# A change to a kernel

A Trainium2 kernel in raw Bass. Each change is traced through the code before it is run; then its result is given, and at the end why.

## The inputs

The reference program's inputs, by name, type and shape:

~~~text
x: float32 [3125, 256]
src: int32 [50000]
dst: int32 [50000]
edge_type_20: int32 [50000]
edge_type_8: int32 [50000]
edge_weight1: float32 [50000, 1]
node_type_4: int32 [3125]
L0_gnn_weight: float32 [20, 256, 256]
L1_gnn_W: float32 [256, 256]
L1_gnn_M: float32 [256, 256]
L2_gnn_k_linears: float32 [4, 256, 256]
L2_gnn_q_linears: float32 [4, 256, 256]
L2_gnn_v_linears: float32 [4, 256, 256]
L2_gnn_a_linears: float32 [4, 256, 256]
L2_gnn_relation_att: float32 [8, 4, 64, 64]
L2_gnn_relation_msg: float32 [8, 4, 64, 64]
L2_gnn_relation_pri: float32 [8, 4]
L2_gnn_skip: float32 [4]
L3_gnn_W: float32 [2, 256, 256]
L3_gnn_b: float32 [2, 256]
L3_gnn_resW: float32 [256, 256]
L3_gnn_resb: float32 [256]
~~~

## The kernel

This version passes the check below. Parts that the changes do not touch are left out, as marked.

~~~python
from contextlib import ExitStack
import concourse.bass as bass
from concourse import mybir
F32 = mybir.dt.float32
I32 = mybir.dt.int32
BF16 = mybir.dt.bfloat16
ALU = mybir.AluOpType
ACT = mybir.ActivationFunctionType
AX = mybir.AxisListType
P = 128
NODES = 3125
EDGES = 50000
D = 256
HEADS = 4
DK = D // HEADS
RELS20 = 20
RELS8 = 8
NTYPES = 4
SQRT_DK = 8.0
EPS = 1e-5
NT = -(-NODES // P)
LAST = NODES - (NT - 1) * P
# ... lines 23 to 32 stand in the diff
NO_DST = 255.0
BIG = 3.0e38
class Named:
    pass
def window(buf, t, lo=0, hi=None):
    hi = buf.shape[2] if hi is None else hi
    return buf[:, bass.ds(t, 1), lo:hi].rearrange("p a b -> p (a b)")
def sems(ctx, nc, stage, *names):
    return [ctx.enter_context(nc.semaphore(f"{stage}_{n}")) for n in names]
def bank(m, b, lo, hi):
    return m.ps[:, b, lo:hi]
def constants(nc, m):
    with ExitStack() as ctx:
        made, used = sems(ctx, nc, "const", "made", "used")
        block = ctx.enter_context(nc.Block())
        @block.gpsimd
        def _(pool):
            nc.gpsimd.iota(m.iota_i[:, :], [[1, P]], base=0, channel_multiplier=0).then_inc(made, 1)
            nc.gpsimd.iota(m.iota_p[:, :], [[1, 1]], base=0, channel_multiplier=1).then_inc(made, 1)
        @block.vector
        def _(dve):
            dve.wait_ge(made, 2)
            nc.vector.tensor_copy(m.cols[:, :], m.iota_i[:, :]).then_inc(used, 1)
            nc.vector.tensor_copy(m.rowid[:, :], m.iota_p[:, :]).then_inc(used, 1)
            nc.vector.memset(m.ones[:, :], 1.0).then_inc(used, 1)
            nc.vector.memset(m.eps[:, :], EPS).then_inc(used, 1)
            dve.wait_ge(used, 2)
            nc.vector.tensor_scalar(m.ident[:, :], m.cols[:, :], m.rowid[:, :], None, ALU.is_equal)
            nc.vector.tensor_scalar(m.lower[:, :], m.cols[:, :], m.rowid[:, :], None, ALU.is_gt)
def sort_and_relation_table(nc, m, a):
    with ExitStack() as ctx:
        def sb(name, shape, dt=F32):
            return ctx.enter_context(nc.sbuf_tensor(name, shape, dt))
# ... lines 66 to 71 left out
        onehot = sb("onehot", [EP, NT, EJ], BF16)
# ... lines 73 to 78 left out
        rec = sb("rec", [EP, EJ, REC])
        pos = sb("pos", [EP, EJ])
        slots = sb("slots", [EP, 2, 8], I32)
        rows = sb("rows", [EP, 2, 8, REC])
        w20 = sb("w20", [P, 2, RELS20 * D])
        xs = sb("xs0", [P, 2, D])
        xt = sb("xt0", [P, 2, 2, P])
        half = RELS20 * D // 2
        tb = sb("tb0", [P, 2, half])
        (inputs, edges_in, x_in, x_zero, w_in, blank, chain, sums_ready, totals, sorted_, staged,
         xs_ready, turned, xt_ready, product, evac_dve, evac_act, edge_ids, records_in) = sems(
            ctx, nc, "sort", "inputs", "edges_in", "x_in", "x_zero", "w_in", "blank", "chain", "sums_ready",
            "totals", "sorted", "staged", "xs_ready", "turned", "xt_ready", "product", "evac_dve",
            "evac_act", "edge_ids", "records_in")
        scattered = sems(ctx, nc, "sort", "scattered0", "scattered1")
        stored = sems(ctx, nc, "sort", "stored0", "stored1")
        block = ctx.enter_context(nc.Block())
        GROUPS = RELS20 * D // 512
        HG = GROUPS // 2
        table = m.table20.rearrange("(n r) d -> n (r d)", r=RELS20)
        SG = 8
        NG = EJ // SG
        @block.sync
        def _(sp):
            ev = lambda v: v.rearrange("(p j) -> p j", p=EP)
            sp.dma_start(dst_i[:, :], ev(a.dst)).then_inc(edges_in, 16)
            sp.wait_ge(x_zero, 1)
            sp.dma_start(m.x[:, 0:NT - 1, :], a.x[0:(NT - 1) * P, :].rearrange("(t p) d -> p t d", p=P)).then_inc(x_in, 16)
            sp.dma_start(m.x[0:LAST, NT - 1, :], a.x[(NT - 1) * P:NODES, :]).then_inc(x_in, 16)
            for r in range(RELS20):
                sp.dma_start(w20[:, :, r * D:(r + 1) * D], a.w20[r].rearrange("(k p) d -> p k d", p=P)).then_inc(w_in, 16)
            sp.dma_start(src_i[:, :], ev(a.src)).then_inc(inputs, 16)
# ... lines 111 to 187 left out
        def _(dve):
            steps = [0]
            def step(ins):
                steps[0] += 1
                ins.then_inc(chain, 1)
                dve.wait_ge(chain, steps[0])
# ... lines 194 to 246 left out
            def stage(g, b, first):
# ... lines 248 to 252 left out
            def node_tile(t, first):
                dve.wait_ge(turned, t + 1)
                nc.vector.tensor_copy(xt[:, 0, :, :], bank(m, 6, 0, D).rearrange("p (k n) -> p k n", k=2)).then_inc(xt_ready, 1)
                for g in range(0, GROUPS, 2):
                    if not first:
                        dve.wait_ge(stored[g // HG], t * 16)
                    dve.wait_ge(product, t * GROUPS + g + 1)
                    nc.vector.tensor_copy(tb[:, g // HG, (g % HG) * 512:(g % HG + 1) * 512],
                                          bank(m, g % 6, 0, 512)).then_inc(evac_dve, 1)
            stage(0, 0, True)
            stage(1, 1, True)
            node_tile(0, True)
            with dve.Fori(1, NT, 1) as t:
                for b in (0, 1):
                    stage(t * 2 + b, b, False)
                node_tile(t, False)
    with ExitStack() as ctx:
        back, = sems(ctx, nc, "sorted", "records_back")
        block = ctx.enter_context(nc.Block())
        @block.sync
        def _(sp):
            sp.dma_start(m.rec[:, :, :], m.records.rearrange("(p t) f -> p t f", p=P)).then_inc(back, 16)
# ... lines 275 to 565 stand in the diff
        block = ctx.enter_context(nc.Block())
        @block.vector
        def _(dve):
            steps = [0]
            def step(ins):
                steps[0] += 1
                ins.then_inc(chain, 1)
                dve.wait_ge(chain, steps[0])
# ... lines 574 to 586 left out
        def _(act):
            act.wait_ge(stats_ready, 1)
            nc.scalar.activation(m.std[:, :], m.mv[:, :, 1], ACT.Sqrt, bias=m.eps[:, :], scale=1.0).then_inc(root_ready, 1)
def dense_pair(nc, m, stage, src, w_left, w_right, table, left_scale, left_keep, right_keep, right_bias):
    with ExitStack() as ctx:
        def sb(name, shape, dt=F32):
            return ctx.enter_context(nc.sbuf_tensor(f"{stage}_{name}", shape, dt))
# ... lines 594 to 597 left out
        weights_in, xs_ready, turned, xt_ready, product, tb_ready, kept = sems(
            ctx, nc, stage, "weights_in", "xs_ready", "turned", "xt_ready", "product", "tb_ready", "kept")
        stored = [sems(ctx, nc, stage, f"stored{b}")[0] for b in (0, 1)]
        block = ctx.enter_context(nc.Block())
# ... lines 602 to 689 left out
def attention_tables(nc, m, a):
    with ExitStack() as ctx:
        def sb(name, shape, dt=F32):
            return ctx.enter_context(nc.sbuf_tensor(name, shape, dt))
# ... lines 694 to 707 left out
        stored = sems(ctx, nc, "att", "stored_k", "stored_v")
        block = ctx.enter_context(nc.Block())
# ... lines 710 to 801 left out
            def step(ins):
                steps[0] += 1
                ins.then_inc(chain, 1)
                dve.wait_ge(chain, steps[0])
# ... lines 806 to 833 left out
def attention_output(nc, m, a):
    with ExitStack() as ctx:
        def sb(name, shape, dt=F32):
            return ctx.enter_context(nc.sbuf_tensor(name, shape, dt))
# ... lines 838 to 846 left out
        weights_in, small_in, types_zero, chain, exp_ready, divided, xs_ready, turned, xt_ready, product, summed, own = sems(
            ctx, nc, "out", "weights_in", "small_in", "types_zero", "chain", "exp_ready", "divided", "xs_ready",
            "turned", "xt_ready", "product", "summed", "own")
        block = ctx.enter_context(nc.Block())
# ... lines 851 to 879 left out
        def _(act):
            act.wait_ge(small_in, 48)
            nc.scalar.activation(gate[:, :], skip[:, :], ACT.Exp, scale=-1.0).then_inc(exp_ready, 1)
            act.wait_ge(divided, 1)
            nc.scalar.activation(xs[:, 0, :], m.acc[:, 0, 0:D], ACT.Copy).then_inc(xs_ready, 1)
            with act.Fori(1, NT, 1) as t:
                act.wait_ge(turned, t)
                act.wait_ge(turned, 1)
                nc.scalar.activation(xs[:, 0, :], window(m.acc, t, 0, D), ACT.Copy).then_inc(xs_ready, 1)
        @block.vector
        def _(dve):
            steps = [0]
            def step(ins):
                steps[0] += 1
                ins.then_inc(chain, 1)
                dve.wait_ge(chain, steps[0])
# ... lines 896 to 905 left out
            for ty in range(NTYPES):
                ins = nc.vector.tensor_scalar(gates[:, ty, :], types_i[:, :], float(ty), skip[:, ty:ty + 1], ALU.is_equal, ALU.mult)
            step(ins)
            def tile(t, first):
# ... lines 910 to 914 left out
                for ty in range(NTYPES):
# ... lines 916 to 919 left out
                    ins = nc.vector.scalar_tensor_tensor(out, bank(m, 1 + ty // 2, (ty % 2) * D, (ty % 2 + 1) * D),
# ... lines 921 to 925 left out
def vector_block(nc, m, stage, body):
    with ExitStack() as ctx:
        chain, = sems(ctx, nc, stage, "chain")
        block = ctx.enter_context(nc.Block())
        @block.vector
        def _(dve):
            steps = [0]
            def step(ins):
                steps[0] += 1
                ins.then_inc(chain, 1)
                dve.wait_ge(chain, steps[0])
            body(step)
def four_graph_layers(nc, a, out):
    with ExitStack() as ctx:
        def sb(name, shape, dt=F32):
            return ctx.enter_context(nc.sbuf_tensor(name, shape, dt))
# ... lines 942 to 944 left out
        m.cols = sb("cols", [P, P])
        m.rowid = sb("rowid", [P, 1])
        m.ones = sb("ones", [P, P])
        m.eps = sb("eps", [P, 1])
        m.ident = sb("ident", [P, P])
        m.lower = sb("lower", [P, P])
        m.tile_ids = sb("tile_ids", [1, TILES])
        m.win = sb("win", [1, TILES], I32)
        m.x = sb("x", [P, NT, D])
        m.rec = sb("rec_all", [P, TILES, REC])
# ... lines 955 to 960 stand in the diff
        m.tick, m.sp_tick = sems(ctx, nc, "own", "tick", "sp_tick")
        constants(nc, m)
        with ExitStack() as c2:
            made, = sems(c2, nc, "ids", "made")
            ids_i = c2.enter_context(nc.sbuf_tensor("ids_i", [1, TILES], I32))
            block = c2.enter_context(nc.Block())
            @block.gpsimd
            def _(pool):
                nc.gpsimd.iota(ids_i[:, :], [[1, TILES]], base=0, channel_multiplier=0).then_inc(made, 1)
            @block.vector
            def _(dve):
                dve.wait_ge(made, 1)
# ... lines 973 to 982 stand in the diff
        m.rstd = sb("rstd", [P, NT])
        m.dis = sb("dis", [P, NT])
        m.q = sb("q", [P, NT, D])
# ... lines 986 to 997 stand in the diff
        vector_block(nc, m, "count", lambda step: step(nc.vector.memset(m.acc[:, :, D:ACCW], 0.0)))
        dense_pair(nc, m, "conv", m.x, a.m1, a.w1, m.table1, None, None, m.acc, None)
        aggregate_edges(nc, m, "conv_edges", m.table1, F_SRC, count=True)
        def after_conv(step):
            relu_add(step)
            step(nc.vector.tensor_scalar(m.dis[:, :], m.acc[:, :, D], 1.0, None, ALU.add))
        layer_norm(nc, m, "conv", after_conv, m.x)
        with ExitStack() as c2:
            rooted, = sems(c2, nc, "dis", "rooted")
            block = c2.enter_context(nc.Block())
            @block.scalar
            def _(act):
                nc.scalar.activation(m.std[:, :], m.dis[:, :], ACT.Sqrt).then_inc(rooted, 1)
            @block.vector
            def _(dve):
                nc.vector.memset(m.acc[:, :, :], 0.0)
                dve.wait_ge(rooted, 1)
                nc.vector.reciprocal(m.dis[:, :], m.std[:, :])
            @block.sync
            def _(sp):
                for k, v in enumerate((a.b[0], a.b[1], a.resb)):
                    sp.dma_start(m.bias[:, k, :], v.rearrange("(o n) -> o n", o=1).to_broadcast([P, D])).then_inc(m.bias_in, 16)
                sp.wait_ge(m.bias_in, 48)
# ... lines 1021 to 1030 left out
        def conv_out(step, into):
            for t in range(NT):
                ins = nc.vector.scalar_tensor_tensor(into[:, t, 0:D], m.acc[:, t, 0:D], m.dis[:, t:t + 1], m.q[:, t, :],
# ... lines 1034 to 1051 left out
            def _(sp):
                sp.dma_start(out[0:(NT - 1) * P, :].rearrange("(t p) d -> p t d", p=P), h[:, 0:NT - 1, :]).then_inc(stored, 16)
                sp.dma_start(out[(NT - 1) * P:NODES, :], h[0:LAST, NT - 1, :]).then_inc(stored, 16)
                sp.wait_ge(stored, 32)
# ... lines 1056 to 1076 left out
~~~

## The check

Each version is built for the chip and then run in the instruction-level simulator with its race detector on. The run must end, and the outputs must be finite and agree with the reference within bounds. A version can fail by a data race, a semaphore race, a deadlock, NaN or inf, wrong values, a read of memory that it has not written, or a refusal by the build. The simulator fills memory that was never written with NaN and refuses most reads of bytes that still belong to an earlier tile. The race detector takes semaphore waits and drains, with what follows from them, as order. Queue order serves between TensorE's matmuls and transposes, except in the row-tile case below; on another engine it does not order a compute instruction's write after an earlier compute instruction's read, whatever the distance. It also counts as data races, when nothing orders them, two engines on one PSUM bank and 32-partition quadrant, reads included; two matmuls from different row tiles of one tiling mode into one bank and quadrant; and two Pool instructions in which different Q7 cores both read or both write the same 16 partitions, the cores being counted from each operand's start partition. A wait on an engine's compute instruction covers its earlier compute instructions. Most reads of SBUF or PSUM bytes last written under another tensor's name are refused, padding included.

## Change 1, to the kernel above

~~~diff
--- before.py
+++ after.py
@@ -23,10 +23,11 @@
 ROWS = NT * P
 EP = 125
 EJ = EDGES // EP
-TILE_UNROLL = 8
-TILES = -(-((EDGES + NT * (P - 1)) // P) // TILE_UNROLL) * TILE_UNROLL
-CHUNK = TILE_UNROLL // 2
-GATHERS_PER_STAGE = 16 * (TILES // TILE_UNROLL)
+SLOTS = 16
+TILES = -(-((EDGES + NT * (P - 1)) // P) // SLOTS) * SLOTS
+CHUNK = 4
+CHUNKS = SLOTS // CHUNK
+GATHERS_PER_STAGE = 16 * (TILES // SLOTS)
 ACCW = D + HEADS
 REC = 8
 F_ROW20, F_SRC, F_ROW8, F_DST, F_WEIGHT = range(5)
@@ -275,291 +276,364 @@
             sp.wait_ge(back, 16)
 def fld_i(fld, k):
     return fld[:, k, :].bitcast(I32)
-def chunk_of_records(act, nc, m, t, par, field, free, c_free, ready):
-    act.wait_ge(free, c_free)
-    act.wait_ge(free, 1)
-    nc.scalar.activation(m.rows_i[:, par, :], m.rec[:, bass.ds(t, CHUNK), field], ACT.Copy)
-    nc.scalar.activation(m.chunk[:, par, :, :], m.rec[:, bass.ds(t, CHUNK), :], ACT.Copy).then_inc(ready, 1)
-def gather(pool, table, m, k, par, j, sem):
-    pool.indirect_dma_start(
-        out=m.g[:, k, 0:D], out_offset=None, in_=table,
-        in_offset=bass.IndirectOffsetOnAxis(ap=m.rows_i[:, par, j:j + 1], axis=0)).then_inc(sem, 16)
+def edge_buffers(ctx, nc, m, stage):
+    m.g = ctx.enter_context(nc.sbuf_tensor(f"{stage}_g", [P, SLOTS, ACCW], F32))
+    m.onehot = ctx.enter_context(nc.sbuf_tensor(f"{stage}_onehot", [P, SLOTS, P], F32))
+    m.dst_bc = ctx.enter_context(nc.sbuf_tensor(f"{stage}_dst_bc", [P, 2, CHUNK * P], F32))
+    before = m.gathers_before
+    m.gathers_before += GATHERS_PER_STAGE
+    return m.gathered, before
+def stage_records(act, nc, m, t, c, field, used, ready):
+    act.wait_ge(used, t + CHUNK)
+    act.wait_ge(used, 1)
+    nc.scalar.activation(m.rows_i[:, c, :], m.rec[:, bass.ds(t, CHUNK), field], ACT.Copy)
+    nc.scalar.activation(m.chunk[:, c, :, :], m.rec[:, bass.ds(t, CHUNK), :], ACT.Copy).then_inc(ready, 1)
+def gather_all(pool, m, table, staged, used):
+    with pool.Fori(0, TILES // SLOTS, 1) as turn:
+        i = turn * SLOTS
+        for k in range(SLOTS):
+            if k % CHUNK == 0:
+                pool.wait_ge(staged, turn * CHUNKS + k // CHUNK + 1)
+            pool.wait_ge(used, i + k + 1)
+            pool.sem_inc(m.tick, 1)
+            pool.indirect_dma_start(
+                out=m.g[:, k, 0:D], out_offset=None, in_=table,
+                in_offset=bass.IndirectOffsetOnAxis(ap=m.rows_i[:, k // CHUNK, k % CHUNK:k % CHUNK + 1], axis=0)
+            ).then_inc(m.gathered[k], 16)
+def windows_of(eng, m, t):
+    return [eng.value_load(m.win[0:1, bass.ds(t + j, 1)], min_val=0, max_val=NT - 1) for j in range(CHUNK)]
+def over_chunks(eng, step, lag):
+    total = TILES // CHUNK
+    assert lag <= CHUNKS
+    for s in range(CHUNKS):
+        step(s, s, lambda d: s - d >= 0)
+    with eng.Fori(1, total // CHUNKS, 1) as turn:
+        for c in range(CHUNKS):
+            step(turn * CHUNKS + c, c, lambda d: d >= 0)
+    for s in range(total, total + lag):
+        step(s, s % CHUNKS, lambda d: s - d < total)
 def aggregate_edges(nc, m, stage, table, field, weighted=False, count=False):
     width = D + 1 if count else D
-    with ExitStack() as ctx:
-        gathered, base = m.gathered, m.gathers_before
-        m.gathers_before += GATHERS_PER_STAGE
-        multiplied, onehot_ready, added, chunk_ready = sems(
-            ctx, nc, stage, "multiplied", "onehot_ready", "added", "chunk_ready")
+    BANKS = 8
+    with ExitStack() as ctx:
+        gathered, base = edge_buffers(ctx, nc, m, stage)
+        multiplied, onehot_ready, added, staged = sems(
+            ctx, nc, stage, "multiplied", "onehot_ready", "added", "staged")
         block = ctx.enter_context(nc.Block())
         @block.gpsimd
         def _(pool):
-            with pool.Fori(0, TILES // TILE_UNROLL, 1) as turn:
-                i = turn * TILE_UNROLL
-                for k in range(TILE_UNROLL):
-                    if k % CHUNK == 0:
-                        pool.wait_ge(chunk_ready, turn * 2 + k // CHUNK + 1)
-                    pool.wait_ge(multiplied, i + k + 1)
-                    pool.sem_inc(m.tick, 1)
-                    gather(pool, table, m, k, k // CHUNK, k % CHUNK, gathered[k])
+            gather_all(pool, m, table, staged, multiplied)
         @block.scalar
         def _(act):
-            with act.Fori(0, TILES // TILE_UNROLL, 1) as turn:
-                i = turn * TILE_UNROLL
-                for c in (0, 1):
-                    chunk_of_records(act, nc, m, i + c * CHUNK, c, field, multiplied, i + (c + 1) * CHUNK, chunk_ready)
+            with act.Fori(0, TILES // SLOTS, 1) as turn:
+                for c in range(CHUNKS):
+                    stage_records(act, nc, m, turn * SLOTS + c * CHUNK, c, field, multiplied, staged)
         @block.tensor
         def _(pe):
-            pe.sem_inc(multiplied, TILE_UNROLL)
-            with pe.Fori(0, TILES // TILE_UNROLL, 1) as turn:
-                i = turn * TILE_UNROLL
-                for k in range(TILE_UNROLL):
+            pe.sem_inc(multiplied, SLOTS)
+            with pe.Fori(0, TILES // SLOTS, 1) as turn:
+                i = turn * SLOTS
+                for k in range(SLOTS):
                     pe.wait_ge(gathered[k], base + turn * 16 + 16)
                     pe.wait_ge(added, i + k + 1)
                     pe.wait_ge(onehot_ready, i + k + 1)
-                    pe.matmul(bank(m, k, 0, width), m.onehot[:, k, :], m.g[:, k, 0:width],
+                    pe.matmul(bank(m, k % BANKS, 0, width), m.onehot[:, k, :], m.g[:, k, 0:width],
                               start=True, stop=True).then_inc(multiplied, 1)
         @block.vector
         def _(dve):
             if count:
-                nc.vector.memset(m.g[:, :, D:D + 1], 1.0).then_inc(added, TILE_UNROLL)
+                nc.vector.memset(m.g[:, :, D:D + 1], 1.0).then_inc(added, BANKS)
             else:
-                dve.sem_inc(added, TILE_UNROLL)
-            with dve.Fori(0, TILES // TILE_UNROLL, 1) as turn:
-                i = turn * TILE_UNROLL
-                for c in (0, 1):
-                    wins = [dve.value_load(m.win[0:1, bass.ds(i + (c * CHUNK + j), 1)], min_val=0, max_val=NT - 1)
-                            for j in range(CHUNK)]
-                    dve.wait_ge(chunk_ready, turn * 2 + c + 1)
-                    for j in range(CHUNK):
-                        k = c * CHUNK + j
-                        dve.wait_ge(multiplied, i + k + 1)
-                        rec = m.chunk[:, c, j, :]
-                        if weighted:
-                            nc.vector.tensor_scalar(m.onehot[:, k, :], m.cols[:, :], rec[:, F_DST:F_DST + 1],
-                                                    rec[:, F_WEIGHT:F_WEIGHT + 1], ALU.is_equal, ALU.mult).then_inc(onehot_ready, 1)
-                        else:
-                            nc.vector.tensor_scalar(m.onehot[:, k, :], m.cols[:, :], rec[:, F_DST:F_DST + 1], None,
-                                                    ALU.is_equal).then_inc(onehot_ready, 1)
-                    for j in range(CHUNK):
-                        k = c * CHUNK + j
-                        dve.wait_ge(multiplied, i + k + 1 + TILE_UNROLL)
-                        dve.wait_ge(added, i + k + TILE_UNROLL)
-                        acc = window(m.acc, wins[j], 0, width)
-                        nc.vector.tensor_tensor(acc, acc, bank(m, k, 0, width), ALU.add).then_inc(added, 1)
+                dve.sem_inc(added, BANKS)
+            def onehots(s, c):
+                dve.wait_ge(staged, s + 1)
+                for j in range(CHUNK):
+                    k = c * CHUNK + j
+                    dve.wait_ge(multiplied, s * CHUNK + j + 1)
+                    rec = m.chunk[:, c, j, :]
+                    if weighted:
+                        ins = nc.vector.tensor_scalar(m.onehot[:, k, :], m.cols[:, :], rec[:, F_DST:F_DST + 1],
+                                                      rec[:, F_WEIGHT:F_WEIGHT + 1], ALU.is_equal, ALU.mult)
+                    else:
+                        ins = nc.vector.tensor_scalar(m.onehot[:, k, :], m.cols[:, :], rec[:, F_DST:F_DST + 1], None,
+                                                      ALU.is_equal)
+                    ins.then_inc(onehot_ready, 1)
+            def add(s, c):
+                t = s * CHUNK
+                wins = windows_of(dve, m, t)
+                for j in range(CHUNK):
+                    dve.wait_ge(multiplied, t + j + 1 + SLOTS)
+                    dve.wait_ge(added, t + j + BANKS)
+                    acc = window(m.acc, wins[j], 0, width)
+                    nc.vector.tensor_tensor(acc, acc, bank(m, (c * CHUNK + j) % BANKS, 0, width), ALU.add).then_inc(added, 1)
+            def step(s, c, live):
+                if live(0):
+                    onehots(s, c)
+                if live(1):
+                    add(s - 1, (c - 1) % CHUNKS)
+            over_chunks(dve, step, 1)
+def destination_rows(nc, m):
+    with ExitStack() as ctx:
+        turned, copied, stored = sems(ctx, nc, "rows", "turned", "copied", "stored")
+        flat = ctx.enter_context(nc.sbuf_tensor("flat_rows", [P, 4, P], F32))
+        block = ctx.enter_context(nc.Block())
+        parts = [(b, min(P, TILES - b * P)) for b in range(-(-TILES // P))]
+        @block.tensor
+        def _(pe):
+            for b, n in parts:
+                mm = pe.transpose(m.ps[0:n, 0, b * P:(b + 1) * P], m.rec[:, b * P:b * P + n, F_DST], m.ident[:, :])
+            mm.then_inc(turned, 1)
+        @block.vector
+        def _(dve):
+            dve.wait_ge(turned, 1)
+            for b, n in parts:
+                ins = nc.vector.tensor_copy(flat[0:n, b, :], m.ps[0:n, 0, b * P:(b + 1) * P])
+            ins.then_inc(copied, 1)
+        @block.sync
+        def _(sp):
+            sp.wait_ge(copied, 1)
+            for b, n in parts:
+                sp.dma_start(m.dst_rows[b * P * P:(b * P + n) * P].rearrange("(t e) -> t e", e=P),
+                             flat[0:n, b, :]).then_inc(stored, 16)
+            sp.wait_ge(stored, 16 * len(parts))
+def spread_rows(sp, m, used, loaded):
+    with sp.Fori(0, TILES // (2 * CHUNK), 1) as pair:
+        for b in (0, 1):
+            sp.wait_ge(used, pair * 2 + b + 1)
+            sp.dma_start(m.dst_bc[:, b, :],
+                         m.dst_rows[bass.ds((pair * 2 + b) * (CHUNK * P), CHUNK * P)]
+                         .rearrange("(o n) -> o n", o=1).to_broadcast([P, CHUNK * P])).then_inc(loaded[b], 16)
 def attention_scores(nc, m):
-    R = 4
     with ExitStack() as ctx:
         def sb(name, shape, dt=F32):
             return ctx.enter_context(nc.sbuf_tensor(name, shape, dt))
-        onehot_t = sb("onehot_t", [P, R, P])
+        R = 2 * CHUNK
+        onehot_t = sb("onehot_t", [P, 2, CHUNK * P])
         off = sb("off", [P, R, P])
-        masked = sb("masked", [P, R, HEADS, P])
-        prod = sb("prod", [P, D])
-        sc = sb("sc", [P, R, HEADS])
-        tmax = sb("tmax", [P, HEADS])
-        gathered, base = m.gathered, m.gathers_before
-        m.gathers_before += GATHERS_PER_STAGE
-        (multiplied, onehot_ready, chunk_ready, turned, turned_copied, q_spread, scored, masked_ready,
-         masked_turned, maxed, own) = sems(
-            ctx, nc, "score", "multiplied", "onehot_ready", "chunk_ready", "turned", "turned_copied",
-            "q_spread", "scored", "masked_ready", "masked_turned", "maxed", "own")
+        masked = sb("masked", [P, CHUNK, HEADS, P])
+        prod = sb("prod", [P, 2, CHUNK, D])
+        sc = sb("sc", [P, 2, CHUNK * HEADS])
+        tmax = sb("tmax", [P, CHUNK, HEADS])
+        gathered, base = edge_buffers(ctx, nc, m, "score")
+        (staged, spread_ready, q_spread, scored, saved, multiplied, masked_ready, masked_turned, reduced, maxed,
+         zeroed) = sems(
+            ctx, nc, "score", "staged", "spread_ready", "q_spread", "scored", "saved", "multiplied",
+            "masked_ready", "masked_turned", "reduced", "maxed", "zeroed")
+        loaded = sems(ctx, nc, "score", "loaded0", "loaded1")
         block = ctx.enter_context(nc.Block())
+        @block.sync
+        def _(sp):
+            spread_rows(sp, m, spread_ready, loaded)
         @block.gpsimd
         def _(pool):
-            with pool.Fori(0, TILES // TILE_UNROLL, 1) as turn:
-                i = turn * TILE_UNROLL
-                for k in range(TILE_UNROLL):
-                    if k % CHUNK == 0:
-                        pool.wait_ge(chunk_ready, turn * 2 + k // CHUNK + 1)
-                    pool.wait_ge(scored, i + k + 1)
-                    pool.sem_inc(m.tick, 1)
-                    gather(pool, m.table8k, m, k, k // CHUNK, k % CHUNK, gathered[k])
+            gather_all(pool, m, m.table8k, staged, scored)
         @block.tensor
         def _(pe):
-            pe.wait_ge(own, 1)
-            def max_part(t, k):
-                pe.wait_ge(masked_ready, t + 1)
-                pe.wait_ge(maxed, t + 1)
-                for h in range(HEADS):
-                    mm = pe.transpose(bank(m, 4 + k % 4, h * P, (h + 1) * P), masked[:, k % R, h, :], m.ident[:, :])
-                mm.then_inc(masked_turned, 1)
-            with pe.Fori(0, TILES // TILE_UNROLL, 1) as turn:
-                i = turn * TILE_UNROLL
-                for c in (0, 1):
-                    wins = [pe.value_load(m.win[0:1, bass.ds(i + (c * CHUNK + j), 1)], min_val=0, max_val=NT - 1)
-                            for j in range(CHUNK)]
+            def step(s, c, live):
+                if live(0):
+                    wins = windows_of(pe, m, s * CHUNK)
+                    pe.wait_ge(spread_ready, s + 3)
                     for j in range(CHUNK):
-                        k = c * CHUNK + j
-                        pe.wait_ge(turned_copied, i + k + 1)
-                        pe.wait_ge(onehot_ready, i + k + 1)
-                        pe.transpose(bank(m, k % 2, 0, P), m.onehot[:, k, :], m.ident[:, :]).then_inc(turned, 1)
-                        pe.wait_ge(scored, i + k + 7)
-                        pe.wait_ge(turned_copied, i + k + 3)
-                        pe.matmul(bank(m, 2 + k % 2, 0, D), onehot_t[:, k % R, :], window(m.q, wins[j]),
+                        pe.wait_ge(multiplied, s * CHUNK + j + 1)
+                        pe.matmul(bank(m, j, 0, D), onehot_t[:, c % 2, j * P:(j + 1) * P], window(m.q, wins[j]),
                                   start=True, stop=True).then_inc(q_spread, 1)
+                if live(1):
                     for j in range(CHUNK):
-                        max_part(i + (c * CHUNK + j), c * CHUNK + j)
+                        pe.wait_ge(masked_ready, (s - 1) * CHUNK + j + 1)
+                        pe.wait_ge(reduced, (s - 1) * CHUNK + j + 1)
+                        for h in range(HEADS):
+                            mm = pe.transpose(bank(m, 4 + j, h * P, (h + 1) * P), masked[:, j, h, :], m.ident[:, :])
+                        mm.then_inc(masked_turned, 1)
+            over_chunks(pe, step, 1)
         @block.scalar
         def _(act):
-            act.wait_ge(own, 1)
-            with act.Fori(0, TILES // TILE_UNROLL, 1) as turn:
-                i = turn * TILE_UNROLL
-                for c in (0, 1):
-                    chunk_of_records(act, nc, m, i + c * CHUNK, c, F_ROW8, scored, i + (c + 1) * CHUNK, chunk_ready)
+            def step(s, c, live):
+                if live(-1):
+                    stage_records(act, nc, m, (s + 1) * CHUNK, (c + 1) % CHUNKS, F_ROW8, scored, staged)
+                if live(1):
+                    b, t = (c - 1) % 2, (s - 1) * CHUNK
+                    act.wait_ge(scored, t + CHUNK + SLOTS)
                     for j in range(CHUNK):
-                        k = c * CHUNK + j
-                        act.wait_ge(q_spread, i + k + 1)
-                        act.wait_ge(turned, i + k + 1)
-                        nc.scalar.activation(onehot_t[:, k % R, :], bank(m, k % 2, 0, P), ACT.Copy).then_inc(turned_copied, 1)
-                    for j in range(CHUNK):
-                        k = c * CHUNK + j
-                        act.wait_ge(masked_turned, i + k + 1)
-                        act.wait_ge(scored, i + k + 1 + TILE_UNROLL)
+                        act.wait_ge(masked_turned, t + j + 1)
                         for h in range(HEADS):
-                            ins = nc.scalar.activation(masked[:, k % R, h, :], off[:, k % R, :], ACT.Identity,
-                                                       bias=sc[:, k % R, h:h + 1], scale=1.0)
+                            ins = nc.scalar.activation(masked[:, j, h, :], off[:, b * CHUNK + j, :], ACT.Identity,
+                                                       bias=sc[:, b, j * HEADS + h:j * HEADS + h + 1], scale=1.0)
                         ins.then_inc(masked_ready, 1)
+            act.wait_ge(zeroed, 1)
+            stage_records(act, nc, m, 0, 0, F_ROW8, scored, staged)
+            over_chunks(act, step, 1)
         @block.vector
         def _(dve):
-            dve.sem_inc(scored, TILE_UNROLL)
-            dve.sem_inc(turned_copied, 2)
-            dve.sem_inc(q_spread, R)
-            dve.sem_inc(masked_turned, R)
-            dve.sem_inc(maxed, R)
-            nc.vector.memset(m.mx[:, :, :], -BIG).then_inc(own, 1)
-            with dve.Fori(0, TILES // TILE_UNROLL, 1) as turn:
-                i = turn * TILE_UNROLL
-                for c in (0, 1):
-                    wins = [dve.value_load(m.win[0:1, bass.ds(i + (c * CHUNK + j), 1)], min_val=0, max_val=NT - 1)
-                            for j in range(CHUNK)]
-                    dve.wait_ge(chunk_ready, turn * 2 + c + 1)
-                    for j in range(CHUNK):
-                        k = c * CHUNK + j
-                        dst = m.chunk[:, c, j, F_DST:F_DST + 1]
-                        nc.vector.tensor_scalar(m.onehot[:, k, :], m.cols[:, :], dst, None, ALU.is_equal).then_inc(onehot_ready, 1)
-                        nc.vector.tensor_scalar(off[:, k % R, :], m.cols[:, :], dst, -BIG, ALU.not_equal, ALU.mult)
-                    for j in range(CHUNK):
-                        k = c * CHUNK + j
-                        dve.wait_ge(gathered[k], base + turn * 16 + 16)
-                        dve.wait_ge(q_spread, i + k + 1 + R)
-                        nc.vector.tensor_tensor(prod[:, :], m.g[:, k, 0:D], bank(m, 2 + k % 2, 0, D), ALU.mult).then_inc(own, 1)
-                        dve.wait_ge(own, (i + k) * 2 + 2)
-                        nc.vector.tensor_reduce(sc[:, k % R, :], prod[:, :].rearrange("p (h d) -> p h d", h=HEADS),
-                                                AX.X, ALU.add).then_inc(scored, 1)
-                        dve.wait_ge(scored, i + k + 1 + TILE_UNROLL)
-                        nc.vector.tensor_copy(window(m.scores, i + k), sc[:, k % R, :]).then_inc(own, 1)
-                    for j in range(CHUNK):
-                        k = c * CHUNK + j
-                        dve.wait_ge(masked_turned, i + k + 1 + R)
-                        nc.vector.tensor_reduce(tmax[:, :], bank(m, 4 + k % 4, 0, 512).rearrange("p (h e) -> p h e", h=HEADS),
-                                                AX.X, ALU.max).then_inc(maxed, 1)
-                        dve.wait_ge(maxed, i + k + 1 + R)
-                        mx = window(m.mx, wins[j])
-                        nc.vector.tensor_tensor(mx, mx, tmax[:, :], ALU.max).then_inc(m.mx_written, 1)
-                        dve.wait_ge(m.mx_written, i + k + 1)
+            dve.sem_inc(scored, SLOTS)
+            dve.sem_inc(spread_ready, 2)
+            dve.sem_inc(multiplied, CHUNK)
+            dve.sem_inc(masked_turned, CHUNK)
+            dve.sem_inc(reduced, CHUNK)
+            nc.vector.memset(m.mx[:, :, :], -BIG).then_inc(zeroed, 1)
+            def masks(s, c):
+                b = c % 2
+                dve.wait_ge(q_spread, s * CHUNK - CHUNK) if not isinstance(s, int) else None
+                dve.wait_ge(loaded[b], (s - b) * 8 + 16)
+                nc.vector.tensor_scalar(onehot_t[:, b, :], m.dst_bc[:, b, :], m.rowid[:, :], None,
+                                        ALU.is_equal).then_inc(spread_ready, 1)
+                dve.wait_ge(staged, s + 1)
+                if not (isinstance(s, int) and s < 2):
+                    dve.wait_ge(masked_ready, (s - 1) * CHUNK)
+                for j in range(CHUNK):
+                    nc.vector.tensor_scalar(off[:, b * CHUNK + j, :], m.cols[:, :], m.chunk[:, c, j, F_DST:F_DST + 1],
+                                            -BIG, ALU.not_equal, ALU.mult)
+            def scores(s, c):
+                b, t = c % 2, s * CHUNK
+                for j in range(CHUNK):
+                    dve.wait_ge(gathered[c * CHUNK + j], base + (s - c) * (16 // CHUNKS) + 16)
+                    dve.wait_ge(q_spread, t + j + 1)
+                    nc.vector.tensor_tensor(prod[:, b, j, :], m.g[:, c * CHUNK + j, 0:D], bank(m, j, 0, D),
+                                            ALU.mult).then_inc(multiplied, 1)
+                dve.wait_ge(multiplied, t + 2 * CHUNK)
+                nc.vector.tensor_reduce(sc[:, b, :], prod[:, b, :, :].rearrange("p j (h d) -> p (j h) d", h=HEADS),
+                                        AX.X, ALU.add).then_inc(scored, CHUNK)
+                dve.wait_ge(scored, t + CHUNK + SLOTS)
+                nc.vector.tensor_copy(m.scores[:, bass.ds(t, CHUNK), :].rearrange("p t h -> p (t h)"), sc[:, b, :])
+            def maxima(s, c):
+                t = s * CHUNK
+                wins = windows_of(dve, m, t)
+                for j in range(CHUNK):
+                    dve.wait_ge(masked_turned, t + j + 1 + CHUNK)
+                    nc.vector.tensor_reduce(tmax[:, j, :], bank(m, 4 + j, 0, 512).rearrange("p (h e) -> p h e", h=HEADS),
+                                            AX.X, ALU.max).then_inc(reduced, 1)
+                for j in range(CHUNK):
+                    dve.wait_ge(reduced, t + CHUNK + CHUNK)
+                    if not (isinstance(s, int) and s == 0 and j == 0):
+                        dve.wait_ge(maxed, t + j)
+                    mx = window(m.mx, wins[j])
+                    nc.vector.tensor_tensor(mx, mx, tmax[:, j, :], ALU.max).then_inc(maxed, 1)
+            def step(s, c, live):
+                if live(0):
+                    masks(s, c)
+                if live(1):
+                    scores(s - 1, (c - 1) % CHUNKS)
+                if live(2):
+                    maxima(s - 2, (c - 2) % CHUNKS)
+            over_chunks(dve, step, 2)
 def attention_sum(nc, m):
-    R = 4
     with ExitStack() as ctx:
         def sb(name, shape, dt=F32):
             return ctx.enter_context(nc.sbuf_tensor(name, shape, dt))
-        onehot_t = sb("onehot_t2", [P, R, P])
-        diff = sb("diff", [P, R, HEADS])
+        R = 2 * CHUNK
+        onehot_t = sb("onehot_t2", [P, 2, CHUNK * P])
+        diff = sb("diff", [P, 2, CHUNK, HEADS])
         vx = sb("vx", [P, R, ACCW])
-        gathered, base = m.gathered, m.gathers_before
-        m.gathers_before += GATHERS_PER_STAGE
-        (multiplied, onehot_ready, chunk_ready, turned, turned_copied, max_spread, diff_ready, exp_ready,
-         weighted, added) = sems(
-            ctx, nc, "sum", "multiplied", "onehot_ready", "chunk_ready", "turned", "turned_copied",
-            "max_spread", "diff_ready", "exp_ready", "weighted", "added")
+        gathered, base = edge_buffers(ctx, nc, m, "sum")
+        (staged, spread_ready, onehot_ready, max_spread, diff_ready, exp_ready, by_act, by_dve, multiplied,
+         added) = sems(
+            ctx, nc, "sum", "staged", "spread_ready", "onehot_ready", "max_spread", "diff_ready", "exp_ready",
+            "by_act", "by_dve", "multiplied", "added")
+        loaded = sems(ctx, nc, "sum", "loaded0", "loaded1")
         block = ctx.enter_context(nc.Block())
+        DVE_HEADS, ACT_HEADS = (0, 1), (2, 3)
+        @block.sync
+        def _(sp):
+            spread_rows(sp, m, spread_ready, loaded)
         @block.gpsimd
         def _(pool):
-            with pool.Fori(0, TILES // TILE_UNROLL, 1) as turn:
-                i = turn * TILE_UNROLL
-                for k in range(TILE_UNROLL):
-                    if k % CHUNK == 0:
-                        pool.wait_ge(chunk_ready, turn * 2 + k // CHUNK + 1)
-                    pool.wait_ge(multiplied, i + k + 1)
-                    pool.sem_inc(m.tick, 1)
-                    gather(pool, m.table8v, m, k, k // CHUNK, k % CHUNK, gathered[k])
+            gather_all(pool, m, m.table8v, staged, multiplied)
         @block.tensor
         def _(pe):
-            pe.sem_inc(multiplied, TILE_UNROLL)
-            with pe.Fori(0, TILES // TILE_UNROLL, 1) as turn:
-                i = turn * TILE_UNROLL
-                for c in (0, 1):
-                    wins = [pe.value_load(m.win[0:1, bass.ds(i + (c * CHUNK + j), 1)], min_val=0, max_val=NT - 1)
-                            for j in range(CHUNK)]
+            def step(s, c, live):
+                if live(0):
+                    wins = windows_of(pe, m, s * CHUNK)
+                    pe.wait_ge(spread_ready, s + 3)
+                    pe.wait_ge(diff_ready, s + 1)
                     for j in range(CHUNK):
-                        k = c * CHUNK + j
-                        pe.wait_ge(turned_copied, i + k + 1)
-                        pe.wait_ge(onehot_ready, i + k + 1)
-                        pe.transpose(bank(m, k % 2, 0, P), m.onehot[:, k, :], m.ident[:, :]).then_inc(turned, 1)
-                        pe.wait_ge(diff_ready, i + k + 1)
-                        pe.wait_ge(turned_copied, i + k + 3)
-                        pe.matmul(bank(m, 2 + k % 2, 0, HEADS), onehot_t[:, k % R, :], window(m.mx, wins[j]),
-                                  start=True, stop=True).then_inc(max_spread, 1)
+                        mm = pe.matmul(bank(m, c % 2, j * HEADS, (j + 1) * HEADS), onehot_t[:, c % 2, j * P:(j + 1) * P],
+                                       window(m.mx, wins[j]), start=True, stop=True)
+                    mm.then_inc(max_spread, 1)
+                if live(2):
+                    t, cc = (s - 2) * CHUNK, (c - 2) % CHUNKS
                     for j in range(CHUNK):
-                        k = c * CHUNK + j
-                        pe.wait_ge(added, i + k + 1)
-                        pe.wait_ge(weighted, i + k + 1)
-                        pe.matmul(bank(m, 4 + k % 4, 0, ACCW), m.onehot[:, k, :], vx[:, k % R, :],
+                        pe.wait_ge(added, t + j + 1)
+                        pe.wait_ge(by_dve, t + j + 1)
+                        pe.wait_ge(by_act, t + j + 1)
+                        pe.matmul(bank(m, 4 + j, 0, ACCW), m.onehot[:, cc * CHUNK + j, :], vx[:, (cc % 2) * CHUNK + j, :],
                                   start=True, stop=True).then_inc(multiplied, 1)
+            over_chunks(pe, step, 2)
         @block.scalar
         def _(act):
-            with act.Fori(0, TILES // TILE_UNROLL, 1) as turn:
-                i = turn * TILE_UNROLL
-                for c in (0, 1):
-                    chunk_of_records(act, nc, m, i + c * CHUNK, c, F_ROW8, multiplied, i + (c + 1) * CHUNK, chunk_ready)
+            def step(s, c, live):
+                if live(-1):
+                    stage_records(act, nc, m, (s + 1) * CHUNK, (c + 1) % CHUNKS, F_ROW8, multiplied, staged)
+                if live(1):
+                    b = (c - 1) % 2
+                    act.wait_ge(multiplied, (s - 1) * CHUNK + CHUNK + SLOTS - R)
+                    act.wait_ge(diff_ready, s - 1 + 3)
+                    nc.scalar.activation(vx[:, b * CHUNK:(b + 1) * CHUNK, D:ACCW], diff[:, b, :, :], ACT.Exp).then_inc(exp_ready, 1)
+                if live(2):
+                    b, t, cc = c % 2, (s - 2) * CHUNK, (c - 2) % CHUNKS
+                    act.wait_ge(exp_ready, s - 2 + 1)
                     for j in range(CHUNK):
-                        k = c * CHUNK + j
-                        act.wait_ge(max_spread, i + k + 1)
-                        act.wait_ge(turned, i + k + 1)
-                        nc.scalar.activation(onehot_t[:, k % R, :], bank(m, k % 2, 0, P), ACT.Copy).then_inc(turned_copied, 1)
-                    for j in range(CHUNK):
-                        k = c * CHUNK + j
-                        act.wait_ge(multiplied, i + k + 5)
-                        act.wait_ge(diff_ready, i + k + 3)
-                        nc.scalar.activation(vx[:, k % R, D:ACCW], diff[:, k % R, :], ACT.Exp).then_inc(exp_ready, 1)
+                        act.wait_ge(gathered[cc * CHUNK + j], base + (s - 2 - cc) * (16 // CHUNKS) + 16)
+                        for h in ACT_HEADS:
+                            ins = nc.scalar.activation(vx[:, b * CHUNK + j, h * DK:(h + 1) * DK],
+                                                       m.g[:, cc * CHUNK + j, h * DK:(h + 1) * DK], ACT.Copy,
+                                                       scale=vx[:, b * CHUNK + j, D + h:D + h + 1])
+                        ins.then_inc(by_act, 1)
+            act.wait_ge(added, 1)
+            stage_records(act, nc, m, 0, 0, F_ROW8, multiplied, staged)
+            over_chunks(act, step, 2)
         @block.vector
         def _(dve):
-            dve.sem_inc(turned_copied, 2)
+            dve.sem_inc(multiplied, SLOTS)
+            dve.sem_inc(spread_ready, 2)
             dve.sem_inc(diff_ready, 2)
-            dve.sem_inc(max_spread, R)
-            dve.sem_inc(exp_ready, R)
-            dve.sem_inc(added, R)
-            with dve.Fori(0, TILES // TILE_UNROLL, 1) as turn:
-                i = turn * TILE_UNROLL
-                for c in (0, 1):
-                    wins = [dve.value_load(m.win[0:1, bass.ds(i + (c * CHUNK + j), 1)], min_val=0, max_val=NT - 1)
-                            for j in range(CHUNK)]
-                    dve.wait_ge(chunk_ready, turn * 2 + c + 1)
-                    for j in range(CHUNK):
-                        k = c * CHUNK + j
-                        dve.wait_ge(multiplied, i + k + 1)
-                        nc.vector.tensor_scalar(m.onehot[:, k, :], m.cols[:, :], m.chunk[:, c, j, F_DST:F_DST + 1], None,
-                                                ALU.is_equal).then_inc(onehot_ready, 1)
-                    for j in range(CHUNK):
-                        k = c * CHUNK + j
-                        dve.wait_ge(exp_ready, i + k + 1)
-                        dve.wait_ge(max_spread, i + k + 1 + R)
-                        nc.vector.tensor_tensor(diff[:, k % R, :], window(m.scores, i + k), bank(m, 2 + k % 2, 0, HEADS),
-                                                ALU.subtract).then_inc(diff_ready, 1)
-                    for j in range(CHUNK):
-                        k = c * CHUNK + j
-                        dve.wait_ge(gathered[k], base + turn * 16 + 16)
-                        dve.wait_ge(exp_ready, i + k + 1 + R)
-                        for h in range(HEADS):
-                            ins = nc.vector.tensor_scalar(vx[:, k % R, h * DK:(h + 1) * DK], m.g[:, k, h * DK:(h + 1) * DK],
-                                                          vx[:, k % R, D + h:D + h + 1], None, ALU.mult)
-                        ins.then_inc(weighted, 1)
-                    for j in range(CHUNK):
-                        k = c * CHUNK + j
-                        dve.wait_ge(multiplied, i + k + 1 + TILE_UNROLL)
-                        dve.wait_ge(added, i + k + R)
-                        acc = window(m.acc, wins[j])
-                        nc.vector.tensor_tensor(acc, acc, bank(m, 4 + k % 4, 0, ACCW), ALU.add).then_inc(added, 1)
+            dve.sem_inc(added, CHUNK)
+            def onehots(s, c):
+                b = c % 2
+                if not (isinstance(s, int) and s < 2):
+                    dve.wait_ge(max_spread, s - 1)
+                dve.wait_ge(loaded[b], (s - b) * 8 + 16)
+                nc.vector.tensor_scalar(onehot_t[:, b, :], m.dst_bc[:, b, :], m.rowid[:, :], None,
+                                        ALU.is_equal).then_inc(spread_ready, 1)
+                dve.wait_ge(staged, s + 1)
+                for j in range(CHUNK):
+                    dve.wait_ge(multiplied, s * CHUNK + j + 1)
+                    nc.vector.tensor_scalar(m.onehot[:, c * CHUNK + j, :], m.cols[:, :], m.chunk[:, c, j, F_DST:F_DST + 1],
+                                            None, ALU.is_equal).then_inc(onehot_ready, 1)
+            def differences(s, c):
+                b = c % 2
+                if not (isinstance(s, int) and s < 2):
+                    dve.wait_ge(exp_ready, s - 1)
+                dve.wait_ge(max_spread, s + 1)
+                nc.vector.tensor_tensor(diff[:, b, :, :].rearrange("p j h -> p (j h)"),
+                                        m.scores[:, bass.ds(s * CHUNK, CHUNK), :].rearrange("p t h -> p (t h)"),
+                                        bank(m, b, 0, CHUNK * HEADS), ALU.subtract).then_inc(diff_ready, 1)
+            def weigh(s, c):
+                b, t = c % 2, s * CHUNK
+                dve.wait_ge(exp_ready, s + 1)
+                for j in range(CHUNK):
+                    dve.wait_ge(gathered[c * CHUNK + j], base + (s - c) * (16 // CHUNKS) + 16)
+                    for h in DVE_HEADS:
+                        ins = nc.vector.tensor_scalar(vx[:, b * CHUNK + j, h * DK:(h + 1) * DK],
+                                                      m.g[:, c * CHUNK + j, h * DK:(h + 1) * DK],
+                                                      vx[:, b * CHUNK + j, D + h:D + h + 1], None, ALU.mult)
+                    ins.then_inc(by_dve, 1)
+            def add(s, c):
+                t = s * CHUNK
+                wins = windows_of(dve, m, t)
+                for j in range(CHUNK):
+                    dve.wait_ge(multiplied, t + j + 1 + SLOTS)
+                    dve.wait_ge(added, t + j + CHUNK)
+                    acc = window(m.acc, wins[j])
+                    nc.vector.tensor_tensor(acc, acc, bank(m, 4 + j, 0, ACCW), ALU.add).then_inc(added, 1)
+            def step(s, c, live):
+                if live(0):
+                    onehots(s, c)
+                if live(1):
+                    differences(s - 1, (c - 1) % CHUNKS)
+                if live(2):
+                    weigh(s - 2, (c - 2) % CHUNKS)
+                if live(3):
+                    add(s - 3, (c - 3) % CHUNKS)
+            over_chunks(dve, step, 3)
 def layer_norm(nc, m, stage, prepare, out):
     with ExitStack() as ctx:
         chain, stats_ready, root_ready = sems(ctx, nc, stage, "norm_chain", "norm_stats", "norm_root")
@@ -955,6 +1029,7 @@
         m.ps = ctx.enter_context(nc.psum_tensor("ps", [P, 8, 512], F32))
         m.records = nc.dram_tensor("records", (P * TILES, REC), F32, kind="Internal").ap()
         m.table20 = nc.dram_tensor("table20", (ROWS * RELS20, D), F32, kind="Internal").ap()
+        m.dst_rows = nc.dram_tensor("dst_rows", (TILES * P,), F32, kind="Internal").ap()
         m.table1 = nc.dram_tensor("table1", (ROWS, D), F32, kind="Internal").ap()
         m.table8k = nc.dram_tensor("table8k", (ROWS * RELS8, D), F32, kind="Internal").ap()
         m.table8v = nc.dram_tensor("table8v", (ROWS * RELS8, D), F32, kind="Internal").ap()
@@ -973,10 +1048,8 @@
                 nc.vector.tensor_copy(m.tile_ids[:, :], ids_i[:, :])
         sort_and_relation_table(nc, m, a)
         m.acc = sb("acc", [P, NT, ACCW])
-        m.rows_i = sb("rows_i", [P, 2, CHUNK], I32)
-        m.chunk = sb("chunk", [P, 2, CHUNK, REC])
-        m.onehot = sb("onehot_e", [P, TILE_UNROLL, P])
-        m.g = sb("gathered", [P, TILE_UNROLL, ACCW])
+        m.rows_i = sb("rows_i", [P, CHUNKS, CHUNK], I32)
+        m.chunk = sb("chunk", [P, CHUNKS, CHUNK, REC])
         m.stats = sb("stats", [P, NT, 6])
         m.mv = sb("mv", [P, NT, 2])
         m.std = sb("std", [P, NT])
@@ -986,12 +1059,13 @@
         m.mx = sb("mx", [P, NT, HEADS])
         m.scores = sb("scores", [P, TILES, HEADS])
         m.bias = sb("bias", [P, 3, D])
-        m.gathered = sems(ctx, nc, "all", *(f"gathered{k}" for k in range(TILE_UNROLL)))
+        m.gathered = sems(ctx, nc, "all", *(f"gathered{k}" for k in range(SLOTS)))
         m.gathers_before = 0
         m.mx_written, m.bias_in = sems(ctx, nc, "all", "mx_written", "bias_in")
         feat = m.acc[:, :, 0:D]
         def relu_add(step):
             step(nc.vector.scalar_tensor_tensor(feat, feat, 0.0, m.x[:, :, :], ALU.max, ALU.add))
+        destination_rows(nc, m)
         vector_block(nc, m, "zero", lambda step: step(nc.vector.memset(m.acc[:, :, :], 0.0)))
         aggregate_edges(nc, m, "rel", m.table20, F_ROW20, weighted=True)
         layer_norm(nc, m, "rel", relu_add, m.x)
~~~

### Trace

1. Hunks in order.
 - Constants: slots 8 → 16, CHUNK stays 4, CHUNKS=4.
 - `edge_buffers`: per-stage `g`, `onehot`, `dst_bc`.
 - `stage_records`, `gather_all`, `windows_of`, `over_chunks`: new helpers.
 - `aggregate_edges`: 16 slots, 8 banks, adds lagging one chunk.
 - `destination_rows`, `spread_rows`: transposes into bank 0, DRAM `dst_rows`, broadcast loads.
 - `attention_scores`: banks 0-3 for q, 4-7 for maxima, new semaphores.
 - `attention_sum`: banks 0-1 and 4-7, weighting split between two engines.
 - Setup: `dst_rows` allocated, `rows_i`/`chunk` with 4 parts, 16 `gathered` semaphores, the call to `destination_rows`.

2. Constants. 50000 + 25*127 = 53175; 53175 // 128 = 415; rounded up to a multiple of 16, TILES = 416. TILES // SLOTS = 26 turns, 104 chunks, GATHERS_PER_STAGE = 416 per slot. Each slot gets 26 gathers of +16 = 416 per stage, so `base` stays consistent.

3. Space. `g` takes 16*260*4 = 16640 bytes, `onehot` 8192, `dst_bc` 4096. The score stage adds 4096 + 4096 + 8192 + 8192 and about 200, giving some 53.7 KB. Visible persistent tensors (x 25600, acc 26000, q 25600, rec 13312, scores 6656 and small ones) come to about 108 KB. The sum is near 162 KB, far below the roughly 208 KiB the Trainium skill (SBUF page) gives as usable.

4. `destination_rows`. Parts are (0,128), (1,128), (2,128), (3,32). Each transposes `m.rec[:, b*P:b*P+n, F_DST]` into `ps[0:n, 0, b*P:(b+1)*P]`, exactly one 2 KiB bank in total. DVE waits `turned` 1, carried by the last transpose. `flat[0:32, 3, :]` is the only part of slice 3 written and the only part stored. 416*128 elements of `dst_rows` are written and `stored` 64 is awaited before the block ends. `rec` was loaded and awaited by `sp.wait_ge(back, 16)`. Closed.

5. `aggregate_edges`, bank reuse. Tile T waits `added >= T+1`; `added` starts at 8, so bank T%8 was drained of tile T-8 (8 + T-8 + 1 = T+1). One-hot slot: `multiplied >= T+1` with 16 preset means tile T-16 is through. Staging: `used >= t+4` means tile t+3-16 was multiplied, and that matmul waited for its gather and its one-hot, so `rows_i` and `chunk` are free. Does the lagged add starve PE? At step s, DVE has added through chunk s-2 before `onehots(s)`, which needs only tile 4s+3-16 multiplied; that needs adds through tile 4s-21. No cycle.

6. Last trip of the same stage. The tail is s = 104, c = 0: `live(0)` is 104 < 104, false; `live(1)` is 103 < 104, true, so `add(103, 3)` runs. For `count`, the memset of column D raises `added` by 8 before any matmul, and the gather writes only 0:D. Staging here has its own `act.Fori(0, 26)` over all four chunks, so `staged` reaches 104. The stage holds.

7. `attention_scores`, first chunks, for races.
 - `onehot_t[b]`: `masks(2)` has no `q_spread` wait, since s is an int. Can it overwrite chunk 0 while PE reads? At step 1 `scores(0)` waited `q_spread >= 4`, so chunk 0's matmuls are done.
 - `off`: `masks(2)` waits `masked_ready >= 4`, chunk 0's four tiles.
 - `masked[:, j]`: ACT waits `masked_turned >= t+j+1` with 4 preset, so PE has read the previous chunk.
 - `sc[b]`: the reduce for chunk 2 runs at step 3, after `masks(3)` waited `masked_ready >= 8`, covering chunk 0's readers.
 - `dst_bc[b]`: SP waits `spread_ready >= 2*pair+b+1` with 2 preset, so the previous comparison is done.
 All are ordered.

8. Banks. q results use 0-3, guarded by `multiplied >= 4s+j+1` with 4 preset; maxima use 4-7, guarded by `reduced`. PE and DVE never share a bank without a wait.

9. Staging in `attention_scores`. Before its steps ACT issues `stage_records(act, nc, m, 0, 0, ...)`, `staged` = 1. Then each step has `if live(-1): stage_records(act, nc, m, (s + 1) * CHUNK, ...)`. In the four static steps the predicate is `lambda d: s - d >= 0`; with d = -1 it is s+1 >= 0, true. Chunks 1, 2, 3, 4 are staged; `staged` = 5.

10. Is the rest staged in the loop? There `over_chunks` passes `lambda d: d >= 0`. With d = -1 that is -1 >= 0, false, and it is evaluated by Python when the body is built, so the loop body contains no `stage_records` at all. In the tail `s - d < total` is 104 + 1 < 104, false. `staged` therefore ends at 5 out of the 104 needed.

11. Who needs more? DVE at s = 4 waits `staged >= 5`: met. At s = 5 `masks` waits `dve.wait_ge(staged, s + 1)`, 6: never met. Pool, turn 1, k = 4 waits `turn * CHUNKS + k // CHUNK + 1` = 6: never met. Does any other line raise `staged`? Only `stage_records` increments it, and no other engine does.

12. Consequence for the others. DVE stops after comparing chunk 5's `onehot_t`. PE can finish the q matmuls that are released, then waits on `multiplied`, which needs DVE's `scores(5)`. ACT at s = 6 waits `scored` for chunk 5, also from DVE. SP waits on `spread_ready`. Every engine of the block ends at a wait, and the block cannot close.

13. `attention_sum` repeats the pattern: `if live(-1)` in ACT's step, one chunk staged beforehand, the same `over_chunks`; it would stop at chunk 5 likewise. Its banks and weights need no further work, since it comes later.

14. Forecast. The relation and convolution aggregations stage every chunk and look ordered; the space sum is comfortable. The score stage stops on every schedule: `staged` halts at 5 while DVE and Pool wait for 6. No earlier race was found in the chunks that do run, so a hang is expected as the first failure.

Verdict before the run: it deadlocks (chance of passing: 3 in 100).

### Result

The version deadlocked.

~~~text
DeadlockException: Deadlock detected!
simulate(): machine quiescent with 5 timeline(s) still parked — deadlock:
  The program has branches, so an instruction said to be still to come may never run.
  Core 0: DVE is stuck at I-5680 (EventSemaphore, just before kernel.py:483): score_staged (Sem196) is 5 and must be >= 6. Everything found on this core that adds to it has run; ACT I-5051 (Activation, kernel.py:290) is the last in program order.
  Core 0: PL is stuck at I-4013 (RegisterAlu, just before kernel.py:299): score_staged (Sem196) is 5 and must be >= 6. Everything found on this core that adds to it has run; ACT I-5051 (Activation, kernel.py:290) is the last in program order.
  Core 0: PE is stuck at I-12245 (FusedRegOps, just before kernel.py:438): score_multiplied (Sem201) is 20 and must be >= 21. DVE I-5526 (TensorTensor, kernel.py:490) adds 1 on each pass of its loop, and DVE is stuck in that loop at I-5680; 19 more instructions would add to it.
  Core 0: SP is stuck at I-12188 (FusedRegOps, just before kernel.py:403): score_spread_ready (Sem197) is 8 and must be >= 9. DVE I-5503 (TensorScalarPtr, kernel.py:477) adds 1 on each pass of its loop, and DVE is stuck in that loop at I-5680; 3 more instructions would add to it.
  Core 0: ACT is stuck at I-5121 (RegisterAlu, just before kernel.py:459): score_scored (Sem199) is 32 and must be >= 36. DVE I-5545 (TensorReduce, kernel.py:493) adds 4 on each pass of its loop, and DVE is stuck in that loop at I-5680; 4 more instructions would add to it.
~~~

## Why change 1 failed

Another version passed the same check. Against the failing version (the hunks that bear on the fault; 6 others are left out):

~~~diff
--- before.py
+++ after.py
@@ -448,10 +453,10 @@
         @block.scalar
         def _(act):
             def step(s, c, live):
-                if live(-1):
-                    stage_records(act, nc, m, (s + 1) * CHUNK, (c + 1) % CHUNKS, F_ROW8, scored, staged)
-                if live(1):
-                    b, t = (c - 1) % 2, (s - 1) * CHUNK
+                if live(0):
+                    stage_records(act, nc, m, s * CHUNK, c, F_ROW8, scored, staged)
+                if live(2):
+                    b, t = c % 2, (s - 2) * CHUNK
                     act.wait_ge(scored, t + CHUNK + SLOTS)
                     for j in range(CHUNK):
                         act.wait_ge(masked_turned, t + j + 1)
@@ -460,8 +465,7 @@
                                                        bias=sc[:, b, j * HEADS + h:j * HEADS + h + 1], scale=1.0)
                         ins.then_inc(masked_ready, 1)
             act.wait_ge(zeroed, 1)
-            stage_records(act, nc, m, 0, 0, F_ROW8, scored, staged)
-            over_chunks(act, step, 1)
+            over_chunks(act, step, 2)
         @block.vector
         def _(dve):
             dve.sem_inc(scored, SLOTS)
@@ -560,26 +567,25 @@
         @block.scalar
         def _(act):
             def step(s, c, live):
-                if live(-1):
-                    stage_records(act, nc, m, (s + 1) * CHUNK, (c + 1) % CHUNKS, F_ROW8, multiplied, staged)
-                if live(1):
-                    b = (c - 1) % 2
-                    act.wait_ge(multiplied, (s - 1) * CHUNK + CHUNK + SLOTS - R)
-                    act.wait_ge(diff_ready, s - 1 + 3)
+                if live(0):
+                    stage_records(act, nc, m, s * CHUNK, c, F_ROW8, multiplied, staged)
+                if live(2):
+                    b = c % 2
+                    act.wait_ge(multiplied, (s - 2) * CHUNK + CHUNK + SLOTS - R)
+                    act.wait_ge(diff_ready, s + 1)
                     nc.scalar.activation(vx[:, b * CHUNK:(b + 1) * CHUNK, D:ACCW], diff[:, b, :, :], ACT.Exp).then_inc(exp_ready, 1)
-                if live(2):
-                    b, t, cc = c % 2, (s - 2) * CHUNK, (c - 2) % CHUNKS
-                    act.wait_ge(exp_ready, s - 2 + 1)
+                if live(3):
+                    b, cc = (c - 3) % 2, (c - 3) % CHUNKS
+                    act.wait_ge(exp_ready, s - 2)
                     for j in range(CHUNK):
-                        act.wait_ge(gathered[cc * CHUNK + j], base + (s - 2 - cc) * (16 // CHUNKS) + 16)
+                        act.wait_ge(gathered[cc * CHUNK + j], base + (s - 3 - cc) * (16 // CHUNKS) + 16)
                         for h in ACT_HEADS:
                             ins = nc.scalar.activation(vx[:, b * CHUNK + j, h * DK:(h + 1) * DK],
                                                        m.g[:, cc * CHUNK + j, h * DK:(h + 1) * DK], ACT.Copy,
                                                        scale=vx[:, b * CHUNK + j, D + h:D + h + 1])
                         ins.then_inc(by_act, 1)
             act.wait_ge(added, 1)
-            stage_records(act, nc, m, 0, 0, F_ROW8, multiplied, staged)
-            over_chunks(act, step, 2)
+            over_chunks(act, step, 3)
         @block.vector
         def _(dve):
             dve.sem_inc(multiplied, SLOTS)
~~~

The message says `score_staged` "is 5 and must be >= 6", with every adder found having run. In the code only `stage_records` raises it, once per chunk.

ACT stages chunk 0 before its steps, then calls it under `if live(-1)`. In the four unrolled steps `over_chunks` passes `lambda d: s - d >= 0`, true for d = -1, so chunks 1 to 4 follow: 1 + 4 = 5. Inside `eng.Fori` the predicate is `lambda d: d >= 0`. Python evaluates `-1 >= 0` while building, so the loop body holds no staging; the tail's `104 + 1 < 104` is false too.

DVE at s = 5 waits `staged, s + 1`, which is 6. Pool waits for 6 at turn 1, k = 4. DVE stops before `scores(4)`, so `multiplied` stays at 4 + 16 = 20 and `scored` at 16 + 16 = 32, parking PE and ACT. `spread_ready` stays at 2 + 6 = 8, parking SP.

The deciding rule is the code's own predicate. The repair stages chunk `s` under `if live(0)`, true in the loop, drops the early staging call and moves ACT's consuming work one step later, in `attention_sum` as well. That gives 104 stagings: a cure. A chip would hang too (not run): the increments do not exist in the program, and the Trainium skill's hang page names unsatisfiable semaphore waits as a usual cause.

The trace in hindsight. The forecast was right. Steps 9 to 11 decided it: five stagings, then `-1 >= 0` false in the loop body, with 6 wanted by DVE and Pool. Step 12 has two false counts. "which needs DVE's `scores(5)`": PE waits for `multiplied` 21, and 5*4 + 0 + 1 = 21 needs the first product of `scores(4)`, since `masks(5)` blocks ahead of it. "ACT at s = 6 waits `scored` for chunk 5": the wanted 36 is 16 + 4 + 16, chunk 4 at s = 5. Neither changes the outcome. Step 13's second fault, the same staging in `attention_sum`, was not run; the passing version has `live(0)` there. The run settles that the earlier stages finish.

To carry over. When a change drives a pipeline through one helper with separate predicates for the unrolled head, the loop and the tail, evaluate each predicate for every offset used, a negative look-ahead included, and compare the resulting increments with the largest wait.
